# A change to a kernel

A Trainium2 kernel in raw Bass. Each change is traced through the code before it is run; then its result is given, and at the end why.

## The inputs

The reference program's inputs, by name, type and shape:

~~~text
x: float32 [3125, 256]
src: int32 [100000]
dst: int32 [100000]
node_type_24: int32 [3125]
L0_gnn_emb: float32 [24, 256]
L0_gnn_le_W1: float32 [1024, 512]
L0_gnn_le_b1: float32 [1024]
L0_gnn_ln_g: float32 [1024]
L0_gnn_ln_b: float32 [1024]
L0_gnn_le_W2: float32 [256, 1024]
L0_gnn_le_b2: float32 [256]
L0_gnn_W1: float32 [256, 256]
L0_gnn_al1: float32 [4, 64]
L0_gnn_ar1: float32 [4, 64]
L0_gnn_b1: float32 [256]
L0_gnn_W2: float32 [256, 256]
L0_gnn_al2: float32 [4, 64]
L0_gnn_ar2: float32 [4, 64]
L0_gnn_b2: float32 [256]
L0_ffn_gate_w: float32 [256, 8]
L0_ffn_gate_b: float32 [8]
L0_ffn_w1: float32 [8, 256, 1024]
L0_ffn_b1: float32 [8, 1024]
L0_ffn_w2: float32 [8, 1024, 256]
L0_ffn_b2: float32 [8, 256]
L1_gnn_W_w: float32 [256, 256]
L1_gnn_W_b: float32 [256]
L1_gnn_U_w: float32 [256, 256]
L1_gnn_U_b: float32 [256]
L1_gnn_V_w: float32 [256, 256]
L1_gnn_V_b: float32 [256]
L1_gnn_attn_l: float32 [256]
L1_gnn_attn_r: float32 [256]
L1_gnn_gamma: float32 [256]
L1_gnn_beta: float32 [256]
L1_ffn_W1: float32 [256, 1024]
L1_ffn_b1: float32 [1024]
L1_ffn_Wg: float32 [1024, 8]
L1_ffn_bg: float32 [8]
L1_ffn_Wd: float32 [8, 1024, 256]
L1_ffn_bd: float32 [8, 256]
~~~

## The kernel

This version passes the check below. Parts that the changes do not touch are left out, as marked.

~~~python
from contextlib import ExitStack
import numpy as np
import concourse.bass as bass
from concourse import mybir
F32 = mybir.dt.float32
BF16 = mybir.dt.bfloat16
I32 = mybir.dt.int32
U32 = mybir.dt.uint32
ALU = mybir.AluOpType
ACT = mybir.ActivationFunctionType
AX = mybir.AxisListType
ds = bass.ds
P = 128
N = 3125
D = 256
NB = -(-N // P)
NP = NB * P
TAIL = N - (NB - 1) * P
E = 100000
EC = -(-E // P)
ET = 4
# ... lines 22 to 34 left out
CAP = max(1, -(-5 * N // (4 * NE)))
CS = -(-CAP // P) * P
TP = P // 2
TF = CAP // P
LEFT = CAP - TF * P
QK = 3
NX = NE * CS // P
NT = -(-(N + NE * (TP - 1)) // P)
TW = D + H
SPREAD = 20.0
# ... lines 45 to 51 stand in the diff
NL = 4
CK = NB * CW
SPAN = [(0, 8), (2, 12), (6, 16), (8, 20)]
FULL = ET - 1
SPAN_AT = [NB * sum(hi - lo for lo, hi in SPAN[:j]) for j in range(ET)]
RW = SPAN_AT[FULL] + CK
CN = N + CW + 3
# ... lines 59 to 62 left out
NDC = -(-N // DC)
# ... lines 64 to 67 left out
QC = QR + QM
QB = -(-N // 32)
# ... lines 70 to 108 left out
def alloc(nc, ctx, stage=""):
    def sb(name, shape, dt=F32):
        return ctx.enter_context(nc.sbuf_tensor(stage + name, shape, dt))
    def ps(name, shape, dt=F32):
        return ctx.enter_context(nc.psum_tensor(stage + name, shape, dt))
# ... lines 114 to 120 left out
    def sem(name):
        sems.append(nc.alloc_semaphore(stage + name))
        return sems[-1]
    return sb, ps, sem
def ln_stats(nc, v, act_std, X, mv, st, rstd, s_st, s_var, s_std, eps):
    with v.Fori(0, NB) as b:
        nc.vector.bn_stats(st[:, ds(b * 6, 6)], X[:, ds(b * D, D)]).then_inc(s_st, 1)
# ... lines 128 to 141 left out
class Tables:
    def __init__(self, nc, C, A, sb, sem, p, room):
        self.nc, self.C, self.A, self.p = nc, C, A, p
# ... lines 145 to 165 left out
    def gpsimd(self):
        self.nc.gpsimd.iota(self.gidi[:, :], pattern=[[P, GC]], base=0, channel_multiplier=1).then_inc(self.s_gid, 1)
# ... lines 168 to 229 left out
def stage_sort(nc, C, A):
    with ExitStack() as ctx:
        sb, ps, sem = alloc(nc, ctx, "sort_")
# ... lines 233 to 236 left out
        cnt = sb("cnt", [P, NB]); base = sb("base", [P, NB]); tri = sb("tri", [P, P]); onesq = sb("onesq", [P, P])
# ... lines 238 to 241 left out
        s_pairs = sem("s_pairs"); s_e = sem("s_e"); s_tri = sem("s_tri"); s_cnt = sem("s_cnt"); s_base = sem("s_base"); s_v = sem("s_v")
        s_mine = sem("s_mine"); s_run = sem("s_run"); s_place = sem("s_place"); s_done = sem("s_done")
        s_cp = sem("s_cp"); s_sc = [sem(f"s_sc{k}") for k in range(2)]; s_go = sem("s_go"); s_n = sem("s_n"); s_d = sem("s_d"); s_first = sem("s_first")
        def if_unsorted(eng):
            return eng.If(eng.value_load(C.unsorted[0:1, 0:1], min_val=0, max_val=1) == 1)
        with nc.Block(no_gpsimd_drain=True) as block:
# ... lines 248 to 252 left out
            def _(gp):
                with if_unsorted(gp):
                    nc.gpsimd.iota(ei[:, :], pattern=[[1, EC]], base=0, channel_multiplier=EC).then_inc(s_e, 1)
# ... lines 256 to 260 left out
                    def scatter(c, k):
                        nc.gpsimd.tensor_copy(to[k][:, :], placei[:, ds(c, 1)]).then_inc(s_cp, 1)
                        nc.gpsimd.tensor_copy(pair[k][:, :], pairs[:, ds(c, 1), :].rearrange("p c t -> p (c t)")).then_inc(s_cp, 1)
# ... lines 264 to 275 left out
            def _(v):
                with if_unsorted(v):
                    nc.vector.memset(onesq[:, :], 1.0).then_inc(s_cnt, 1)
# ... lines 279 to 282 left out
                    nc.vector.tensor_tensor(cnt[:, :], below[:, 1:NB + 1], below[:, 0:NB], ALU.subtract).then_inc(s_cnt, 1)
# ... lines 284 to 296 left out
                    with v.Fori(0, NB) as b:
                        nc.vector.tensor_scalar(mine[:, :], blk[:, :], C.iota[:, ds(b, 1)], None, ALU.is_equal).then_inc(s_mine, 1)
# ... lines 299 to 301 left out
                        nc.vector.scalar_tensor_tensor(out=run[:, :], in0=run[:, :], scalar=base[:, ds(b, 1)], in1=mine[:, :],
# ... lines 303 to 308 left out
            def _(pe):
                with if_unsorted(pe):
                    pe.wait_ge(s_tri, 2)
                    pe.wait_ge(s_cnt, 2)
                    nc.tensor.matmul(p_base[:, 0:NB], tri[:, :], cnt[:, :], start=True, stop=True).then_inc(s_base, 1)
# ... lines 314 to 321 left out
            t = nc.tensor.matmul(p[:, m * 2 * H:(m + 1) * 2 * H], w_rows[:, kc, m * P:m * P + P], alr[:, kc, :], start=(kc == 0), stop=(kc == KC - 1))
    t.then_inc(s_done, 1)
def when_near(C, eng, want):
    return eng.If(eng.value_load(C.near[0:1, 0:1], min_val=0, max_val=1) == want)
def stage_encode_count(nc, C, A):
    with ExitStack() as ctx:
        sb, ps, sem = alloc(nc, ctx, "encode_")
# ... lines 329 to 335 stand in the diff
            sb, ps, sem = alloc(nc, early, "prep_")
            room = C.feat[:, :]
            srcs = room[:, 0:EC].bitcast(I32); dsts = room[:, EC:2 * EC].bitcast(I32); pairs = room[:, 2 * EC:4 * EC].bitcast(I32).rearrange("p (c t) -> p c t", t=2)
            falls = room[:, 4 * EC:5 * EC]; spare = room[:, 5 * EC:NB * H * HW]; st = srcs.bitcast(F32)
            prd = spare[0:CP, 0:2 * EG].bitcast(I32).rearrange("p (i e) -> p i e", i=2); ramp = spare[:, 2 * EG:2 * EG + CK].bitcast(I32); b1 = spare[0:1, 2 * EG + CK:2 * EG + CK + F]
            padpair = sb("padpair", [P, QC, 2], I32); following = sb("following", [P, 1], I32); labi = sb("labi", [NB, P], I32); labf = sb("labf", [NB, P])
            onesq = sb("onesq", [P, P]); iotai = sb("iotai", [P, P], I32); wrong = sb("wrong", [P, 1]); zcol = sb("zcol", [P, 1])
            prs = sb("prs", [CP, 2, EG], I32)
            hi = sb("hi", [CP, 2, EG], I32); d0 = sb("d0", [CP, 2]); rel = sb("rel", [CP, 2, EG]); low = sb("low", [CP, 2, EG]); key = sb("key", [CP, 2, EG])
            same = hi[:, :, 0:EG - RUN + 1].bitcast(F32); reach = sb("reach", [CP, 2, ET]); begins = sb("begins", [CP, 2, ET]); upper = sb("upper", [CP, ET]); lower = sb("lower", [CP, ET]); runs = sb("runs", [CP, 2]); bad = sb("bad", [CP, 1])
# ... lines 346 to 362 left out
            lastp = CG // 2 - 1
            lastn = E - (CG - 1) * EG
            even = CP // 16 * 16
            with nc.Block(no_gpsimd_drain=True) as block:
                @block.sync
                def _(sp):
                    by_group = [(A[name][0:CP * EG].rearrange("(p e) -> p e", e=EG), A[name][CP * EG:(CG - 1) * EG].rearrange("(p e) -> p e", e=EG)) for name in ("dst", "src")]
# ... lines 370 to 373 left out
                    for t, name, halves in ((prd, "dst", by_group[0]), (prs, "src", by_group[1])):
                        sp.dma_start(t[even:CP, 0, :], halves[0][even:CP, :]).then_inc(s_pr, 16)
                        sp.dma_start(t[even:lastp, 1, :], halves[1][even:lastp, :]).then_inc(s_pr, 16)
                        sp.dma_start(t[lastp:lastp + 1, 1, 0:lastn], A[name][(CG - 1) * EG:E].rearrange("(p e) -> p e", p=1)).then_inc(s_pr, 16)
# ... lines 378 to 401 left out
                def _(gp):
                    nc.gpsimd.memset(C.ident[:, :], 0.0).then_inc(s_pool, 1)
                    nc.gpsimd.iota(iotai[:, :], pattern=[[1, P]], base=0, channel_multiplier=0).then_inc(s_pool, 1)
# ... lines 405 to 407 left out
                    nc.gpsimd.iota(ramp, pattern=[[1, CK]], base=0, channel_multiplier=0).then_inc(s_pool, 1)
# ... lines 409 to 413 left out
                def _(v):
                    nc.vector.memset(prd[even:CP, :, :], -1).then_inc(s_z, 1)
                    nc.vector.memset(prs[even:CP, :, :], 0).then_inc(s_z, 1)
# ... lines 417 to 421 left out
                    nc.vector.memset(following[:, :], N).then_inc(s_ze, 1)
# ... lines 423 to 432 left out
                    nc.vector.tensor_copy(C.iota[:, :], iotai[:, :]).then_inc(s_c, 1)
                    nc.vector.tensor_scalar(C.bigi[:, :], C.ident[:, :], BIG, None, ALU.mult).then_inc(s_c, 1)
                    nc.vector.tensor_copy(C.identb[:, :], C.ident[:, :]).then_inc(s_c, 1)
                    nc.vector.tensor_copy(ramp16[:, :], ramp).then_inc(s_c, 1)
                    v.wait_ge(s_c, 1)
                    v.wait_ge(s_stk, 2)
                    nc.vector.tensor_copy(iotaS[:, :].rearrange("p (s n) -> p s n", n=QP)[:, :, 0:NC],
                                          C.iota[:, 0:NC].unsqueeze(1).broadcast_to([P, 3, NC])).then_inc(s_stk, 1)
# ... lines 441 to 457 left out
                    nc.vector.tensor_copy(d0i[:, :], p_m[0:1, 0:CG]).then_inc(s_v, 1)
                    v.wait_ge(s_turn, 1)
                    nc.vector.tensor_copy(keyT[:, :, :], p_k[:, :, 0:ET * CP]).then_inc(s_tab, 1)
# ... lines 461 to 463 left out
                    nc.vector.tensor_tensor(same, rel[:, :, 0:EG - RUN + 1], rel[:, :, RUN - 1:EG], ALU.is_equal).then_inc(s_bad, 1)
                    v.wait_ge(s_turn, 2)
                    nc.vector.tensor_copy(lowT[:, :, :], p_k[:, :, 0:ET * CP]).then_inc(s_tab, 1)
# ... lines 467 to 469 left out
                    nc.vector.tensor_tensor(begins[:, :, :], starts, lower[:, :].unsqueeze(1).broadcast_to([CP, 2, ET]), ALU.is_lt).then_inc(s_bad, 1)
# ... lines 471 to 474 left out
                    nc.vector.tensor_tensor(reach[:, :, :], reach[:, :, :], upper[:, :].unsqueeze(1).broadcast_to([CP, 2, ET]), ALU.is_ge).then_inc(s_bad, 1)
# ... lines 476 to 481 left out
                    nc.vector.tensor_tensor(reach[:, :, :], reach[:, :, :], runs[:, :].unsqueeze(2).broadcast_to([CP, 2, ET]), ALU.max).then_inc(s_bad, 1)
# ... lines 483 to 501 left out
                    nc.vector.tensor_scalar(ranked[:, :], C.unsorted[:, :], 0.0, None, ALU.is_equal).then_inc(s_g, 1)
                    v.wait_ge(s_g, 2)
                    nc.vector.scalar_tensor_tensor(out=C.dense_ok[:, :], in0=p_m[:, 0:1], scalar=0.0, in1=ranked[:, :], op0=ALU.is_equal, op1=ALU.mult).then_inc(s_g, 1)
# ... lines 505 to 508 left out
                def _(act):
                    act.wait_ge(s_zx, 2)
                    act.dma_start(labi[0:NB - 1, :], A["node_type_24"][0:(NB - 1) * P].rearrange("(b p) -> b p", p=P)).then_inc(s_lab, 16)
                    act.dma_start(labi[NB - 1:NB, 0:TAIL], A["node_type_24"][(NB - 1) * P:N].rearrange("(a p) -> a p", a=1)).then_inc(s_lab, 16)
                    act.dma_start(C.X[0:TAIL // 16 * 16, (NB - 1) * D:NB * D], A["x"][(NB - 1) * P:(NB - 1) * P + TAIL // 16 * 16, :]).then_inc(s_x, 16)
                    act.dma_start(C.X[TAIL // 16 * 16:TAIL, (NB - 1) * D:NB * D], A["x"][(NB - 1) * P + TAIL // 16 * 16:N, :]).then_inc(s_x, 16)
# ... lines 515 to 517 left out
                    flat = C.cnt[:, :, :].rearrange("p b d -> p (b d)").bitcast(F32)
                    cuts = [k * (words // 4) for k in range(4)] + [words]
                    for k in range(4):
                        nc.scalar.copy(flat[:, cuts[k]:cuts[k + 1]], zcol[:, 0:1].broadcast_to([P, cuts[k + 1] - cuts[k]])).then_inc(s_zero, 1)
                    act.wait_ge(s_lw, 2)
                    nc.scalar.copy(lab_w[:, :], p_u[0:ST, :, :].rearrange("p a f -> p (a f)")).then_inc(s_hi, 1)
                    for c in range(FC + 1):
                        if c == 1:
                            act.wait_ge(s_rest, 1)
                            nc.scalar.copy(lab_w[QP:2 * QP, :], part[QP:2 * QP, :]).then_inc(s_hi, 1)
                            nc.scalar.copy(lab_w[2 * QP:ST, :], part[2 * QP:ST, :]).then_inc(s_hi, 1)
                        act.wait_ge(s_p, c + 1)
                        o = w21[:, c, :] if c < FC else b21[:, :]
                        nc.scalar.copy(o, p_z[:, c % 2, 0:D + 2 * H]).then_inc(s_pc, 1)
                    ln_sqrt(nc, act, rstd, s_var, s_std)
                    act.wait_ge(s_rest, 2)
                    nc.scalar.copy(lab_w[2 * QP:ST, :], part[2 * QP:ST, :]).then_inc(s_hi, 1)
# ... lines 535 to 538 left out
                def _(pe):
                    pe.wait_ge(s_pool, 3)
                    pe.wait_ge(s_d0, 1)
                    for i in range(2):
                        t = nc.tensor.transpose(p_m[0:1, i * CP:(i + 1) * CP], d0[:, i:i + 1], C.ident[0:CP, 0:CP])
                    t.then_inc(s_d0T, 1)
                    for turn, (done, rows) in enumerate(((s_key, key), (s_low, low))):
# ... lines 546 to 550 left out
                        for i in range(2):
                            for j in range(ET):
                                t = nc.tensor.transpose(p_k[:, i, j * CP:(j + 1) * CP], rows[:, i, j * P:j * P + P], C.ident[0:CP, 0:CP])
# ... lines 554 to 565 left out
                    nc.tensor.matmul(p_m[:, 0:1], onesq[0:CP, :], bad[:, :], start=True, stop=True).then_inc(s_sum, 1)
# ... lines 567 to 569 left out
                    for c in range(FC + 1):
                        if c >= 2:
                            pe.wait_ge(s_pc, c - 1)
                        for kc in range(KC):
                            lhs = w2[:, kc, c * P:c * P + P] if c < FC else b2r[:, kc, :]
                            t = nc.tensor.matmul(p_z[:, c % 2, 0:D + 2 * H], lhs, wg[:, kc, :], start=(kc == 0), stop=(kc == KC - 1))
                        t.then_inc(s_p, 1)
# ... lines 577 to 598 stand in the diff
        def own(g, j):
            lo, hi = SPAN[j]
            at = SPAN_AT[j] + (lo * NB if j == FULL else 0)
            return R[g % NL][:, at:at + (hi - lo) * NB]
        def near_keys(j):
            return ramp16[:, SPAN[j][0] * NB:SPAN[j][1] * NB]
        def whole(g, j):
            return R[g % NL][:, SPAN_AT[j]:RW] if j == FULL else own(g, j)
        def to_count(g, j):
            lo, hi = (0, CW) if j == FULL else SPAN[j]
            return p_c[g % 2][:, lo * NB:hi * NB]
        def counted(g):
            return p_c[g % 2][:, 0:CK].rearrange("p (d b) -> p b d", b=NB)
        with nc.Block(no_gpsimd_drain=True) as block:
# ... lines 613 to 619 left out
            def _(gp):
                nc.gpsimd.tensor_scalar(back[:, :], C.iota[:, :], -1.0, None, ALU.mult).then_inc(s_back, 1)
                gp.wait_ge(s_back, 1)
                for g in range(CG):
                    if g % 3 == 0:
                        continue
                    i, p = divmod(g, CP)
                    if g >= NL:
                        gp.wait_ge(s_cnt, g - NL + 1)
                    for j in range(ET):
                        nc.gpsimd.tensor_scalar(L[g % NL][:, j, :], back[:, :], lowT[:, i, j * CP + p:j * CP + p + 1], None, ALU.is_equal).then_inc(s_Lp, 1)
            @block.vector
            def _(v):
                def one_hots(g):
# ... lines 634 to 648 stand in the diff
                        v.wait_ge(s_xT, b - 1)
                    nc.vector.tensor_scalar(oh[k][:, :], iotaS[:, :], C.lab[:, b:b + 1], None, ALU.is_equal).then_inc(s_own, 1)
                def moments(b):
                    for c in range(2):
                        v.wait_ge(s_u, b * 2 + c + 1)
                        nc.vector.bn_stats(st2[:, c, :], p_u[:, c, :]).then_inc(s_bn, 1)
                    v.wait_ge(s_bn, b * 3 + 2)
# ... lines 656 to 659 left out
                    nc.vector.tensor_scalar(sd2[:, :], mv2[:, 1:2], 1e-5, None, ALU.add).then_inc(s_var2, 1)
                def inverse(b):
                    v.wait_ge(s_sd, b + 1)
                    nc.vector.reciprocal(rs2[:, :], sd2[:, :]).then_inc(s_rs, 1)
                    v.wait_ge(s_rs, b + 1)
                    nc.vector.scalar_tensor_tensor(out=off2[:, :], in0=mv2[:, 0:1], scalar=-1.0, in1=rs2[:, :], op0=ALU.mult, op1=ALU.mult).then_inc(s_off2, 1)
                def features(b):
# ... lines 667 to 673 stand in the diff
                means = mv[:, :].rearrange("p (b t) -> p b t", t=2)[:, :, 0]
                nc.vector.scalar_tensor_tensor(out=off[:, :], in0=means, scalar=-1.0, in1=rstd[:, :], op0=ALU.mult, op1=ALU.mult).then_inc(s_off, 1)
                for b in range(3):
                    own_hot(b)
                for g in range(NL - 1):
                    one_hots(g)
                moments(0)
                inverse(0)
                for b in range(NB):
                    for j in range(per):
                        g = b * per + j
                        if g + NL - 1 < CG:
                            one_hots(g + NL - 1)
                        if g < CG:
# ... lines 688 to 690 left out
                                moments(b + 1)
                            if j == 5:
                                inverse(b + 1)
                        if j == 6:
                            features(b)
                        if j == 7 and b + 3 < NB:
# ... lines 697 to 715 stand in the diff
                    nc.scalar.activation(xn[b % 2][:, :], C.X[:, b * D:(b + 1) * D], ACT.Identity, bias=off[:, b:b + 1], scale=rstd[:, b:b + 1]).then_inc(s_xn, 1)
                def scaled(b, c):
                    if c == 0:
                        act.wait_ge(s_off2, b + 1)
                        if b >= 1:
                            act.wait_ge(s_zT, b * 2)
                    nc.scalar.activation(z[:, c * 512:c * 512 + 512], p_u[:, c, :], ACT.Identity, bias=off2[:, 0:1], scale=rs2[:, 0:1]).then_inc(s_z, 1)
                def copy_x(b):
# ... lines 724 to 726 left out
                    nc.scalar.copy(xT[b % 2][:, :], p_x[:, 0:KC * P]).then_inc(s_xTc, 1)
                    nc.scalar.copy(ohT[b % 2][:, :], p_x[0:ST, KC * P:KC * P + P]).then_inc(s_xTc, 1)
# ... lines 729 to 731 left out
                def affine(b, a):
                    if a == 0 and b >= 1:
                        act.wait_ge(s_f, b)
                    act.wait_ge(s_zT, b * 2 + a + 1)
                    for c in range(4 * a, 4 * a + 4):
                        nc.scalar.activation(zT[:, c, :], p_z[:, a, (c % 4) * P:(c % 4) * P + P], ACT.Relu, bias=bcol[:, c:c + 1], scale=gcol[:, c:c + 1]).then_inc(s_zTc, 1)
                act.wait_ge(s_w, 48)
                act.wait_ge(s_off, 1)
                normalise(0)
# ... lines 741 to 749 stand in the diff
                for b in range(NB):
                    for j in range(per):
                        g = b * per + j
                        if j == 0 and b + 1 < NB:
# ... lines 754 to 761 stand in the diff
                            scaled(b + 1, j - 5)
                        if j == 7 and b + 3 < NB:
                            normalise(b + 3)
            @block.tensor
            def _(pe):
                def count(g):
# ... lines 768 to 776 stand in the diff
                def turn_x(b):
                    k = b % 2
                    pe.wait_ge(s_xn, b + 1)
                    pe.wait_ge(s_own, b + 1)
                    if b >= 1:
                        pe.wait_ge(s_xTc, b * 2)
                    for c in range(KC):
# ... lines 784 to 831 left out
def stage_scores(nc, C, layer):
    with ExitStack() as ctx:
        sb, ps, sem = alloc(nc, ctx, f"scores{layer}_")
# ... lines 835 to 842 left out
        with nc.Block(no_gpsimd_drain=True) as block:
# ... lines 844 to 856 left out
            def _(v):
# ... lines 858 to 882 left out
                nc.vector.tensor_tensor(C.near[:, :], fits[:, :], C.dense_ok[:, :], ALU.mult).then_inc(s_v, 1)
# ... lines 884 to 886 left out
            def _(act):
                act.wait_ge(s_y, 1)
                nc.scalar.activation(rise[:, :], y[:, :, :].rearrange("p b h -> p (b h)"), ACT.Exp, scale=1.0 - SLOPE).then_inc(s_rise, 1)
                act.wait_ge(s_dd, 1)
                nc.scalar.activation(feat[:, :, HD], dd[:, :, :].rearrange("p b h -> p (b h)"), ACT.Exp).then_inc(s_e, 1)
                nc.scalar.activation(C.steep[:, :], dd[:, :, :].rearrange("p b h -> p (b h)"), ACT.Exp, scale=SLOPE - 1.0).then_inc(s_e, 1)
                act.wait_ge(s_rT, 1)
                nc.scalar.copy(riseT[:, :], p_r[0:NB * H, 0:P]).then_inc(s_rc, 1)
# ... lines 895 to 902 left out
def stage_attend_dense(nc, C, layer):
    with ExitStack() as ctx:
        sb, ps, sem = alloc(nc, ctx, f"dense{layer}_")
# ... lines 906 to 913 left out
        full, last = N // DC, N % DC
# ... lines 915 to 917 left out
        def width(c):
            return min(DC, N - c * DC)
        def blocks(c):
            return -(-width(c) // P)
        with nc.Block(no_gpsimd_drain=True) as block:
# ... lines 923 to 931 left out
            def _(v):
                with when_near(C, v, 1):
                    nc.vector.memset(C.acc[:, (NB - 1) * H * HW:NB * H * HW], 0.0).then_inc(s_pad, 1)
                    for c in range(full):
# ... lines 936 to 938 left out
                        for q in range(NB):
# ... lines 940 to 942 left out
                            for h in range(H):
                                out, rise = W[t % 3][:, h, 0:n].rearrange("p (b d) -> p b d", d=P), B[c % 2][:, 0:blocks(c), h, :]
                                count = C.cnt[:, q, c * DC:c * DC + n].rearrange("p (b d) -> p b d", d=P)
# ... lines 946 to 952 left out
                    for h in range(H):
# ... lines 954 to 958 left out
                        nc.vector.tensor_tensor(ends[h], ends[h], C.cnt[:, :, full * DC:N], ALU.mult).then_inc(s_end, 1)
            @block.scalar
            def _(act):
                with when_near(C, act, 1):
                    def take(c):
# ... lines 964 to 967 left out
                        for a in range(NQ):
                            nc.scalar.copy(part[:, a, 0:n], p_o[c % 2][:, a, 0:n]).then_inc(s_part, 1)
                    def keep(c):
                        for b in range(blocks(c)):
# ... lines 972 to 975 left out
                            for a in range(NQ):
                                lo, hi = a * MT, min(HW, (a + 1) * MT)
                                nc.scalar.copy(to[:, :, lo:hi], p_r[u % 2][0:rows, a, :].rearrange("p (h d) -> p h d", h=H)[:, :, MT - (hi - lo):MT]).then_inc(s_acc, 1)
# ... lines 979 to 983 left out
                    nc.scalar.copy(C.acc[0:last, (NB - 1) * H * HW:NB * H * HW], p_o[0][0:last, 0, 0:H * HW]).then_inc(s_rest, 1)
# ... lines 985 to 1021 left out
def stage_attend(nc, C, A, table, layer):
    with ExitStack() as ctx:
        sb, ps, sem = alloc(nc, ctx, f"attend{layer}_")
# ... lines 1025 to 1043 left out
        s_dl = sem("s_dl"); s_oh = sem("s_oh"); s_T = sem("s_T"); s_cp = sem("s_cp"); s_bc = sem("s_bc")
# ... lines 1045 to 1050 left out
        with nc.Block(no_gpsimd_drain=True) as block:
            @block.sync
            def _(sp):
                with when_near(C, sp, 0):
                    tables.sync(sp)
                    def load(g, k, i):
                        off = sp.value_load(C.gofs[0:1, ds(g, 1)], min_val=0, max_val=E)
                        sp.dma_start(ix[k][:, :, :].rearrange("p c t -> p (c t)"),
                                     C.edges[ds(off, EG), :].rearrange("(p c) t -> p (c t)", c=ET)).then_inc(s_ix[k], 16)
# ... lines 1060 to 1081 left out
            def _(v):
                with when_near(C, v, 0):
# ... lines 1084 to 1096 left out
                    def one_hot(g, k):
                        v.wait_ge(s_ix[k], i_of(g, k) + 16)
                        nc.vector.tensor_scalar(dl[k % 2][:, :], ix[k][:, :, 1], C.gbase[:, ds(g, 1)], None, ALU.subtract).then_inc(s_dl, 1)
                        v.wait_ge(s_dl, g + 1)
                        nc.vector.tensor_tensor(oh[k % 2][:, :, :], C.iota[:, :].unsqueeze(1).broadcast_to([P, ET, P]),
                                                dl[k % 2][:, :].unsqueeze(2).broadcast_to([P, ET, P]), ALU.is_equal).then_inc(s_oh, 1)
# ... lines 1103 to 1106 left out
                    def new_max(g, k, blk):
                        mxb = mx[:, ds(blk * H, H)]
                        erb = C.em[:, ds(blk * 2 * H, H)]
                        mb = C.em[:, ds(blk * 2 * H + H, H)]
# ... lines 1111 to 1136 left out
                    def accumulate(g, k, blk):
                        a = C.acc[:, ds(blk * HD4, HD4)]
# ... lines 1139 to 1144 left out
                    def block_of(g):
                        return v.value_load(C.gblk[0:1, ds(g, 1)], min_val=0, max_val=NB - 1)
# ... lines 1147 to 1167 left out
            def _(act):
                with when_near(C, act, 0):
                    def front(g, k):
                        act.wait_ge(s_T, g + 1)
                        nc.scalar.copy(ohT[k % 2][:, :], p_oT[:, :]).then_inc(s_cp, 1)
                        nc.scalar.copy(elT[k % 2][:, :], p_eT[0:H, :]).then_inc(s_cp, 1)
                        nc.scalar.activation(pen[k % 2][:, :], p_oT[:, :], ACT.Copy, bias=-1.0).then_inc(s_cp, 1)
# ... lines 1175 to 1190 left out
            def _(pe):
                with when_near(C, pe, 0):
                    tables.tensor(pe)
                    pe.wait_ge(s_sel, 2)
                    def transposes(g, k):
                        pe.wait_ge(s_oh, g + 1)
# ... lines 1197 to 1210 left out
                    def expand(g, k, blk):
                        pe.wait_ge(s_em, g + 1)
                        for j in range(ET):
                            t = nc.tensor.matmul(p_ex[:, j, :], ohT[k % 2][:, j * P:j * P + P], C.em[:, ds(blk * 2 * H, 2 * H)], start=True, stop=True)
# ... lines 1215 to 1221 left out
                    def step(g, k, last=False):
                        expand(g, k, pe.value_load(C.gblk[0:1, ds(g, 1)], min_val=0, max_val=NB - 1))
# ... lines 1224 to 1239 left out
def stage_between(nc, C, A):
    with ExitStack() as ctx:
        sb, ps, sem = alloc(nc, ctx, "between_")
# ... lines 1243 to 1252 left out
        with nc.Block(no_gpsimd_drain=True) as block:
# ... lines 1254 to 1288 left out
            def _(act):
                act.wait_ge(s_w, 64)
                for b in range(NB):
# ... lines 1292 to 1294 left out
                    for c in range(KC):
                        nc.scalar.activation(hT[b % 2][:, c * P:c * P + P], p_t[b % 2][:, c * P:c * P + P], ACT.Relu, bias=cols[:, c:c + 1]).then_inc(s_tc, 1)
# ... lines 1297 to 1319 left out
def stage_route(nc, C, A):
    with ExitStack() as ctx:
        sb, ps, sem = alloc(nc, ctx, "route_")
        bias = sb("bias2", [P, D]); den = sb("den2", [P, NB * H])
# ... lines 1324 to 1330 left out
        one = sb("one", [P, NB, NE], BF16); up = sb("up", [P, P]); upb = sb("upb", [P, P], BF16); onesq = sb("onesq2", [P, P], BF16)
# ... lines 1332 to 1339 left out
        s_xa = sem("s_xa"); s_t = sem("s_t"); s_tc = sem("s_tc"); s_l = sem("s_l"); s_lc = sem("s_lc"); s_one = sem("s_one"); s_cs = sem("s_cs")
        s_ex0 = sem("s_ex0"); s_ex1 = sem("s_ex1"); s_lane = sem("s_lane"); s_mark = sem("s_mark"); s_in = sem("s_in"); s_tab = sem("s_tab"); s_out = sem("s_out"); s_xad = sem("s_xad"); s_nil = sem("s_nil"); s_low = sem("s_low"); s_part = sem("s_part"); s_sum = sem("s_sum")
        s_fill = sem("s_fill"); s_next = sem("s_next")
        with nc.Block(no_gpsimd_drain=True) as block:
            @block.sync
            def _(sp):
                sp.dma_start(bias[:, :], A["b2"].partition_broadcast(P)).then_inc(s_w, 16)
# ... lines 1347 to 1366 left out
            def _(gp):
                nc.gpsimd.memset(C.edst[:, :], -1).then_inc(s_fill, 1)
                nc.gpsimd.memset(up[:, :], 1.0).then_inc(s_pl, 1)
                nc.gpsimd.iota(vali[:, :], pattern=[[P, NB]], base=0, channel_multiplier=1).then_inc(s_pl, 1)
# ... lines 1371 to 1379 left out
            def _(v):
# ... lines 1381 to 1388 left out
                nc.vector.tensor_scalar(val[:, :], vali[:, :], float(N), None, ALU.is_lt).then_inc(s_v, 1)
                nc.vector.tensor_copy(lo[:, :], vali[:, 0:1]).then_inc(s_nil, 1)
                nc.vector.memset(nil[:, :], 0.0).then_inc(s_nil, 1)
                nc.vector.tensor_scalar(hi[:, :], C.iota[:, 0:NB], float(-NB), None, ALU.add).then_inc(s_nil, 1)
# ... lines 1393 to 1398 left out
                def shifted(b):
                    v.wait_ge(s_e1, b + 1)
                    nc.vector.tensor_tensor(t1[b % 2][:, :], t1[b % 2][:, :], bias[:, :], ALU.add).then_inc(s_e2, 1)
# ... lines 1402 to 1442 left out
                nc.vector.tensor_scalar(ahead[:, :], C.iota[:, 0:NE], float(-NE), None, ALU.add).then_inc(s_top, 1)
                v.wait_ge(s_top, 2)
                nc.vector.tensor_tensor(ex[:, :, :], lg[:, :, :], top[:, :].unsqueeze(2).broadcast_to([P, NB, NE]), ALU.subtract).then_inc(s_ex0, 1)
                nc.vector.tensor_tensor(cand[:, :, :], lg[:, :, :], top[:, :].unsqueeze(2).broadcast_to([P, NB, NE]), ALU.is_equal).then_inc(s_top, 1)
# ... lines 1447 to 1453 left out
                nc.vector.tensor_tensor(one[:, :, :], C.iota[:, 0:NE].unsqueeze(1).broadcast_to([P, NB, NE]),
                                        ixf[:, :].unsqueeze(2).broadcast_to([P, NB, NE]), ALU.is_equal).then_inc(s_v, 1)
                v.wait_ge(s_v, 6)
                nc.vector.tensor_tensor(one[:, :, :], one[:, :, :], val[:, :].unsqueeze(2).broadcast_to([P, NB, NE]), ALU.mult).then_inc(s_one, 1)
# ... lines 1458 to 1471 left out
                nc.vector.tensor_tensor(pos3[:, :, :], pos3[:, :, :], one[:, :, :], ALU.mult).then_inc(s_v, 1)
# ... lines 1473 to 1491 left out
                nc.vector.tensor_tensor(intile[:, :, :], C.iota[:, 0:NX].unsqueeze(1).broadcast_to([P, NB, NX]),
                                        tile[:, :].unsqueeze(2).broadcast_to([P, NB, NX]), ALU.is_equal).then_inc(s_lane, 1)
# ... lines 1494 to 1508 left out
                for b in range(0, NB, 5):
                    nc.vector.tensor_tensor(inlane[:, b:b + 5, :], C.iota[:, 0:P].unsqueeze(1).broadcast_to([P, 5, P]),
                                            lane[:, b:b + 5].unsqueeze(2).broadcast_to([P, 5, P]), ALU.is_equal).then_inc(s_in, 1)
# ... lines 1512 to 1524 left out
            def _(act):
                for b in range(NB + 1):
# ... lines 1527 to 1529 left out
                    if b >= 1:
# ... lines 1531 to 1533 left out
                        nc.scalar.copy(xT[(b - 1) % 2][:, :], p_t[(b - 1) % 2][:, 0:KC * P]).then_inc(s_tc, 1)
# ... lines 1535 to 1538 left out
                nc.scalar.activation(marks[:, :, 1, :], intile[:, :, :], ACT.Copy, scale=lo[:, 0:1]).then_inc(s_low, 1)
            @block.tensor
            def _(pe):
# ... lines 1542 to 1559 left out
                pe.wait_ge(s_one, 1)
                o = one[:, :, :].rearrange("p b e -> p (b e)")
# ... lines 1562 to 1574 left out
def stage_experts(nc, C, A):
    with ExitStack() as ctx:
        sb, ps, sem = alloc(nc, ctx, "experts_")
# ... lines 1578 to 1597 left out
        s_base = sem("s_base"); s_q = sem("s_q"); s_cnt = sem("s_cnt"); s_b = sem("s_b"); s_tot = sem("s_tot")
        s_edge0 = sem("s_edge0"); s_ix = sem("s_ix"); s_ixg = sem("s_ixg"); s_dl = sem("s_dl"); s_m = sem("s_m"); s_where = sem("s_where"); s_mixed = sem("s_mixed"); s_b3 = sem("s_b3"); s_bs = sem("s_bs")
        b3 = sb("b3", [1, 3 * D]); b3m = sb("b3m", [1, 3 * D], BF16)
        def load_quarter(eng, q, s_ix):
            off = eng.value_load(edge0i[0:1, q:q + 1], min_val=0, max_val=E)
            eng.dma_start(C.ixq[:, q, :, :].rearrange("p c t -> p (c t)"),
                          C.edges[ds(off, P * QR), :].rearrange("(p c) t -> p (c t)", c=QR)).then_inc(s_ix, 16)
        with nc.Block(no_gpsimd_drain=True) as block:
# ... lines 1606 to 1631 left out
            def _(gp):
                nc.gpsimd.iota(basei[:, :], pattern=[[P // H, QN]], base=0, channel_multiplier=0).then_inc(s_base, 1)
                nc.gpsimd.iota(sloti[:, :], pattern=[[0, 1]], base=0, channel_multiplier=1).then_inc(s_base, 1)
                def load_x(e):
# ... lines 1636 to 1638 left out
                    for t in range(TS):
                        n = e * CS // P + t
                        gp.indirect_dma_start(out=xi[k][:, t, :], out_offset=None, in_=C.xa_d[:, :],
                                              in_offset=bass.IndirectOffsetOnAxis(ap=C.ewhere[:, n:n + 1], axis=0), bounds_check=N - 1, oob_is_err=False).then_inc(s_x[k], 16)
# ... lines 1643 to 1668 left out
            def _(v):
                nc.vector.memset(onesq[:, :], 1.0).then_inc(s_q, 1)
                def boundaries():
# ... lines 1672 to 1676 left out
                    nc.vector.tensor_scalar(relb[:, :], C.iota[:, 0:QN + 1], q0[:, 0:1], None, ALU.subtract).then_inc(s_b, 1)
                    v.wait_ge(s_b, 3)
                    for k in range(QK + 2):
                        if k >= 2:
                            v.wait_ge(s_cnt, k - 1)
                        nc.vector.tensor_scalar(junk[k % 2][:, :], rel[:, :], float(k), 0.0, ALU.is_ge, ALU.add, accum_out=nk[:, k:k + 1]).then_inc(s_cnt, 1)
                    v.wait_ge(s_cnt, QK + 2)
# ... lines 1684 to 1696 left out
                    nc.vector.tensor_scalar(ranked[:, :], C.unsorted[:, :], 0.0, None, ALU.is_equal).then_inc(s_q, 1)
                    v.wait_ge(s_q, 4)
                def starts():
                    v.wait_ge(s_tot, 1)
                    nc.vector.tensor_scalar(edge0[:, :], p_q[:, 0:QN + 1], -1.0, float(E), ALU.mult, ALU.add).then_inc(s_q, 1)
                    nc.vector.scalar_tensor_tensor(out=ok[:, :], in0=p_q[:, QN + 1:QN + 2], scalar=0.0, in1=ranked[:, :], op0=ALU.is_equal, op1=ALU.mult).then_inc(s_q, 1)
# ... lines 1703 to 1761 left out
                def shared(p, bias, share, out, w):
                    done, n = tiles[0] + 1, 6 * tiles[0]
                    tiles[0] += 1
                    nc.vector.tensor_tensor(y[0:w, :], p, bias, ALU.add).then_inc(s_yc, 1)
# ... lines 1766 to 1769 left out
                    nc.vector.tensor_scalar(fin[0:w, :], y[0:w, :], 0.0, 0.0, ALU.mult, ALU.is_equal).then_inc(s_guard, 1)
                    nc.vector.tensor_tensor(real[0:w, :], y[0:w, :], y[0:w, :], ALU.is_equal).then_inc(s_guard, 1)
# ... lines 1772 to 1797 left out
            def _(act):
                for e in range(NE):
                    act.wait_ge(s_t, e + 1)
                    nc.scalar.copy(xT[:, :, :], p_t[:, :, 0:CAP]).then_inc(s_tc, 1)
                    for c in range(FC):
                        act.wait_ge(s_h, e * FC + c + 1)
                        nc.scalar.activation(hT[:, c, :], p_h[:, c % 2, 0:CAP], ACT.Relu, bias=b1[:, e, c:c + 1]).then_inc(s_hc, 1)
# ... lines 1805 to 1850 left out
def stage_gated_in(nc, C, A):
    with ExitStack() as ctx:
        sb, ps, sem = alloc(nc, ctx, "gated_in_")
        w3 = sb("w3", [P, KC, 3 * D]); al = sb("al", [P, D]); ar = sb("ar", [P, D]); onesS = sb("onesSg", [ST, P], BF16)
        yb = [sb(f"yb{k}", [P, D]) for k in range(4)]
        st = sb("st", [P, NB * 6]); mv = sb("mv", [P, NB * 2]); rstd = sb("rstd", [P, NB]); off = sb("off", [P, NB]); s_off = sem("s_off")
# ... lines 1857 to 1864 left out
        s_one = sem("s_one"); s_xn = sem("s_xn"); s_t = sem("s_t"); s_tc = sem("s_tc"); s_a = sem("s_a"); s_row = sem("s_row"); s_x = sem("s_x")
# ... lines 1866 to 1868 left out
        with nc.Block(no_gpsimd_drain=True) as block:
            @block.sync
            def _(sp):
# ... lines 1872 to 1878 left out
                def back(b, k):
                    sp.wait_ge(s_row, b * 3 + 1)
                    sp.wait_ge(s_pass, b * 2 + 2)
                    sp.dma_start(C.tab3[ds(b * P, P), :], row[k][:, :]).then_inc(s_rowd[k], 16)
# ... lines 1883 to 2034 left out
def stage_strips(nc, C, A):
    with ExitStack() as ctx:
        sb, ps, sem = alloc(nc, ctx, "strips_")
# ... lines 2038 to 2083 left out
        def each_step(group, tail):
# ... lines 2085 to 2090 left out
            last, one, two = NB - 1, QC, 2 * QC
# ... lines 2092 to 2390 left out
        sb, ps, sem = alloc(nc, ctx, "gated_")
        C.acc3 = C.Wd[:, 0:NB * 2 * D]; C.wr3 = sb("wr3", [P, NB * 3 * D], BF16)
        C.ix = sb("ixall", [P, NG * ET, 2], I32); C.dl = sb("dlall", [P, NG * ET])
# ... lines 2394 to 2561 left out
        sb, ps, sem = alloc(nc, ctx, "gate_")
# ... lines 2563 to 2743 left out
def stage_dense(nc, C, A, out):
    with ExitStack() as ctx:
        sb, ps, sem = alloc(nc, ctx, "dense_")
# ... lines 2747 to 2750 left out
        one = sb("one", [P, NB, NE], BF16); tot = sb("tot", [P, NB, NE]); run = sb("run", [P, NE, NB]); pos3 = sb("pos3", [P, NB, NE])
# ... lines 2752 to 2985 left out
def build(nc, A, out):
    C = Consts()
    C.edge_rows = P * EC + P * QC
    def dram(name, shape, dt=F32):
        return nc.dram_tensor(name, shape, dt, kind="Internal").ap()
    C.edges = dram("edges_d", (C.edge_rows, 2), I32)
    C.gtab_d = dram("gtab_d", (2, GC * P), I32)
    C.tab1 = dram("tab1_d", (NP, TW))
    C.tab2 = dram("tab2_d", (NP, TW))
    C.tab3 = dram("tab3_d", (NP, 2 * D))
    C.rise_d = dram("rise_d", (NB * H, P))
    C.u_d = dram("u_d", (NP, D))
    C.wr_d = dram("wr_d", (3, NP, D), BF16)
    C.hx_d = dram("hx_d", (NP, F + D))
    C.dlr_d = dram("dlr_d", (NB * QC * H, P), BF16)
    C.agg_d = dram("agg_d", (NP, 2 * D))
    C.xa_d = dram("xa_d", (NP, D))
    C.ffn_out = dram("ffn_out_d", (NE * CAP, D))
    with ExitStack() as ctx:
        sb, ps, sem = alloc(nc, ctx)
        C.X = sb("X", [P, NB * D])
        C.ident = sb("ident", [P, P]); C.bigi = sb("bigi", [P, P], BF16); C.identb = sb("identb", [P, P], BF16); C.iota = sb("iota", [P, P]); C.lab = sb("lab", [P, NB])
        C.gofs = sb("gofs", [1, GC * P], I32); C.gblk = sb("gblk_r", [1, GC * P], I32)
        C.gblkb = sb("gblkb", [P, GC * P], I32); C.gbase = sb("gbase", [P, GC * P])
        C.kept = sb("kept", [P, NB]); C.back = sb("back", [P, NB], I32)
        C.unsorted = sb("unsorted", [P, 1], I32); C.even = sb("even", [P, 1], I32)
        with ExitStack() as first:
# ... lines 3013 to 3016 left out
            C.near = sb("near", [P, 1], I32); C.dense_ok = sb("dense_ok", [P, 1])
            C.feat = sb("feat", [P, NB * H * HW])
            counts = ExitStack()
            C.cnt = counts.enter_context(nc.sbuf_tensor("cnt", [P, NB, CN], U8, side="right"))
# ... lines 3021 to 3037 left out
            bias = ExitStack()
            C.b3S = bias.enter_context(nc.sbuf_tensor("b3S", [ST, 3 * D], BF16, side="right"))
            ahead = ExitStack()
            def early(name, shape, dt=F32):
                return ahead.enter_context(nc.sbuf_tensor(name, shape, dt, side="right"))
# ... lines 3043 to 3046 left out
        sb, ps, sem = alloc(nc, ctx)
        C.lg = sb("lg", [P, NB, NE]); C.hrow = sb("hrow", [P, F]); C.s_rows = sem("s_rows")
# ... lines 3049 to 3096 left out
~~~

## The check

Each version is built for the chip and then run in the instruction-level simulator with its race detector on. The run must end, and the outputs must be finite and agree with the reference within bounds. A version can fail by a data race, a semaphore race, a deadlock, NaN or inf, wrong values, a read of memory that it has not written, or a refusal by the build. The simulator fills memory that was never written with NaN and refuses most reads of bytes that still belong to an earlier tile.

## Change 1, to the kernel above

~~~diff
--- before.py
+++ after.py
@@ -45,7 +45,7 @@
 DM = D + 2
 GW = D + 1
 U8 = mybir.dt.uint8
-U16 = mybir.dt.uint16
+F16 = mybir.dt.float16
 CG = -(-E // EG)
 CP = CG // 2
 CW = 20
@@ -329,7 +329,7 @@
         w1 = sb("w1", [P, KC, F]); w21 = sb("w21", [P, FC, D + 2 * H]); b21 = sb("b21", [P, D + 2 * H]); lab_w = sb("lab_w", [ST, F], BF16)
         gcol = sb("gcol", [P, FC]); bcol = sb("bcol", [P, FC]); iotaS = sb("iotaS", [P, ST])
         mv = sb("mv", [P, NB * 2]); rstd = sb("rstd", [P, NB])
-        d0i = sb("d0i", [1, CG], I32); keyT = sb("keyT", [P, 2, ET * CP]); lowT = sb("lowT", [P, 2, ET * CP]); ramp16 = sb("ramp16", [P, CK], U16)
+        d0i = sb("d0i", [1, CG], I32); keyT = sb("keyT", [P, 2, ET * CP]); lowT = sb("lowT", [P, 2, ET * CP]); ramp16 = sb("ramp16", [P, CK], F16)
         s_w = sem("s_w")
         words = NB * CN // 4
         with ExitStack() as early:
@@ -577,22 +577,21 @@
                     pe.wait_ge(s_d, 4)
                     nc.tensor.matmul(p_m[:, 256:257], onesq[:, :], wrong[:, :], start=True, stop=True).then_inc(s_sum, 1)
         sb, ps, sem = alloc(nc, ctx, "mix_")
-        one = sb("one", [P, 1])
         xn = [sb(f"xn{k}", [P, D]) for k in range(2)]
         oh = [sb(f"ohl{k}", [P, ST]) for k in range(2)]
         xT = [sb(f"xT{k}", [P, KC * P]) for k in range(2)]
         ohT = [sb(f"ohlT{k}", [ST, P], BF16) for k in range(2)]
         st2 = sb("st2", [P, 2, 6]); mv2 = sb("mv2", [P, 2]); sd2 = sb("sd2", [P, 1]); rs2 = sb("rs2", [P, 1]); off2 = sb("off2", [P, 1]); off = sb("off", [P, NB])
         z = sb("z", [P, F]); zT = sb("zT", [P, FC, P]); back = sb("back", [P, P])
-        L = [sb(f"L{k}", [P, ET, P], BF16) for k in range(NL)]; away = [sb(f"away{k}", [P, ET, P], BF16) for k in range(2)]
+        L = [sb(f"L{k}", [P, ET, P], BF16) for k in range(NL)]; iob = sb("iob", [P, P], BF16)
         R = [sb(f"R{k}", [P, RW], BF16) for k in range(NL)]
         p_x = ps("p_x", [P, 512]); p_u = ps("p_u", [P, 2, 512]); p_z = ps("p_z", [P, 2, 512]); p_f = ps("p_f", [P, 512])
         p_c = [ps(f"p_c{k}", [P, 512]) for k in range(2)]
-        s_clear = sem("s_clear"); s_one = sem("s_one"); s_off = sem("s_off"); s_own = sem("s_own"); s_off2 = sem("s_off2")
+        s_clear = sem("s_clear"); s_off = sem("s_off"); s_own = sem("s_own"); s_off2 = sem("s_off2")
         s_xn = sem("s_xn"); s_xT = sem("s_xT"); s_xTc = sem("s_xTc"); s_u = sem("s_u"); s_bn = sem("s_bn"); s_var2 = sem("s_var2")
         s_sd = sem("s_sd"); s_rs = sem("s_rs"); s_z = sem("s_z"); s_zT = sem("s_zT"); s_zTc = sem("s_zTc")
         s_f = sem("s_f"); s_row = sem("s_row"); s_rowd = sem("s_rowd")
-        s_oh = sem("s_oh"); s_cnt = sem("s_cnt"); s_add = sem("s_add"); s_away = sem("s_away"); s_L = sem("s_L"); s_back = sem("s_back"); s_Lp = sem("s_Lp")
+        s_oh = sem("s_oh"); s_cnt = sem("s_cnt"); s_add = sem("s_add"); s_away = sem("s_away"); s_put = sem("s_put"); s_L = sem("s_L"); s_back = sem("s_back"); s_iob = sem("s_iob"); s_Lp = sem("s_Lp")
         feat = C.feat[:, :].rearrange("p (b h d) -> p b h d", h=H, d=HW)
         per = -(-CG // NB)
         order = [FULL] + list(range(FULL))
@@ -634,15 +633,19 @@
                     i, p = divmod(g, CP)
                     if g >= NL:
                         v.wait_ge(s_cnt, g - NL + 1)
+                    if g % 3 == 0:
+                        for j in range(ET):
+                            nc.vector.tensor_scalar(L[g % NL][:, j, :], iob[:, :], lowT[:, i, j * CP + p:j * CP + p + 1], None, ALU.is_equal).then_inc(s_L, 1)
                     for j in order:
                         nc.vector.tensor_scalar(own(g, j), near_keys(j), keyT[:, i, j * CP + p:j * CP + p + 1], None, ALU.is_equal).then_inc(s_oh, 1)
                 def add(g):
                     at = v.value_load(d0i[0:1, g:g + 1], min_val=0, max_val=N - 1)
-                    a = C.cnt[:, :, ds(at, CW)]
+                    a = C.cnt[:, :, ds(at, 1)].rearrange("p b d -> p (b d)")
                     v.wait_ge(s_cnt, g + 1)
                     if g > 0:
                         v.wait_ge(s_add, g)
-                    nc.vector.tensor_tensor(a, a, counted(g), ALU.add).then_inc(s_add, 1)
+                        v.wait_ge(s_put, g)
+                    nc.vector.tensor_tensor(a, a, counted(g)[:, :, 0], ALU.add).then_inc(s_add, 1)
                 def own_hot(b):
                     k = b % 2
                     if b >= 2:
@@ -667,7 +670,8 @@
                     v.wait_ge(s_f, b + 1)
                     nc.vector.tensor_tensor(feat[:, b, :, 0:HD], p_f[:, 0:D].rearrange("p (h d) -> p h d", h=H), b21[:, 0:D].rearrange("p (h d) -> p h d", h=H), ALU.add).then_inc(s_row, 1)
                     nc.vector.tensor_tensor(C.ler[:, b * 2 * H:(b + 1) * 2 * H], p_f[:, D:D + 2 * H], b21[:, D:D + 2 * H], ALU.add).then_inc(s_row, 1)
-                nc.vector.memset(one[:, :], 1.0).then_inc(s_one, 1)
+                nc.vector.tensor_scalar(iob[:, :], C.iota[:, :], -1.0, None, ALU.mult).then_inc(s_iob, 1)
+                v.wait_ge(s_iob, 1)
                 for k in range(NL):
                     nc.vector.memset(R[k][:, SPAN_AT[FULL]:RW], 0.0).then_inc(s_clear, 1)
                 v.wait_ge(s_clear, NL)
@@ -697,19 +701,12 @@
                             own_hot(b + 3)
             @block.scalar
             def _(act):
-                def near(g):
-                    if g % 3:
-                        return
-                    i, p = divmod(g, CP)
-                    k = g // 3 % 2
-                    if g >= 6:
-                        act.wait_ge(s_L, g // 3 - 1)
-                    for j in range(ET):
-                        nc.scalar.activation(away[k][:, j, :], C.iota[:, :], ACT.Abs, bias=lowT[:, i, j * CP + p:j * CP + p + 1]).then_inc(s_away, 1)
-                    act.wait_ge(s_away, (g // 3 + 1) * ET)
-                    if g >= NL:
-                        act.wait_ge(s_cnt, g - NL + 1)
-                    nc.scalar.activation(L[g % NL][:, :, :], away[k][:, :, :], ACT.Relu, bias=one[:, 0:1], scale=-1.0).then_inc(s_L, 1)
+                def put(g):
+                    at = act.value_load(d0i[0:1, g:g + 1], min_val=0, max_val=N - 1)
+                    act.wait_ge(s_cnt, g + 1)
+                    if g > 0:
+                        act.wait_ge(s_put, g)
+                    nc.scalar.copy(C.cnt[:, :, ds(at + 1, CW - 1)], counted(g)[:, :, 1:CW]).then_inc(s_put, 1)
                 def normalise(b):
                     if b >= 2:
                         act.wait_ge(s_xT, b - 1)
@@ -741,9 +738,6 @@
                 normalise(1)
                 copy_x(0)
                 normalise(2)
-                act.wait_ge(s_one, 1)
-                for g in range(NL - 1):
-                    near(g)
                 root(0)
                 scaled(0, 0)
                 scaled(0, 1)
@@ -754,8 +748,8 @@
                             copy_x(b + 1)
                         if j < 2:
                             affine(b, j)
-                        if g + NL - 1 < CG:
-                            near(g + NL - 1)
+                        if g < CG:
+                            put(g)
                         if j == 4 and b + 1 < NB:
                             root(b + 1)
                         if j in (5, 6) and b + 1 < NB:
@@ -768,9 +762,10 @@
                     if g >= CG:
                         return
                     pe.wait_ge(s_oh, (g + 1) * ET)
-                    pe.wait_ge(s_Lp if g % 3 else s_L, (g - g // 3) * ET if g % 3 else g // 3 + 1)
+                    pe.wait_ge(s_Lp if g % 3 else s_L, (g - g // 3) * ET if g % 3 else (g // 3 + 1) * ET)
                     if g >= 2:
                         pe.wait_ge(s_add, g - 1)
+                        pe.wait_ge(s_put, g - 1)
                     for j in order:
                         t = nc.tensor.matmul(to_count(g, j), L[g % NL][:, j, :], whole(g, j), start=(j == FULL), stop=(j == order[-1]))
                     t.then_inc(s_cnt, 1)
~~~

### Trace

1. Hunks in order.
- Constants: `U16` is replaced by `F16`.
- `ramp16` [P, CK] becomes fp16.
- Allocations: `one`, `away` and `s_one` go; `iob` [P, P] bf16, `s_put` and `s_iob` come.
- Vector `one_hots`: for `g % 3 == 0` VectorE writes `L[g % NL]`, four increments of `s_L`. `add` touches only column `ds(at, 1)` of `C.cnt`, reads `counted(g)[:, :, 0]` and gains `v.wait_ge(s_put, g)`.
- Vector prologue: `iob` is written from `C.iota`, with a wait on `s_iob`.
- Scalar: `near` is replaced by `put`, which copies `counted(g)[:, :, 1:CW]` from `p_c[g % 2]` into `C.cnt[:, :, ds(at + 1, CW - 1)]`.
- Scalar prologue: the `s_one` wait and the `near` calls go.
- Scalar loop: `put(g)` for `g < CG`.
- PE `count`: the `s_L` target becomes `(g // 3 + 1) * ET`, and `pe.wait_ge(s_put, g - 1)` is added.

2. Numbers. NB = 25, CW = 20, CK = 500, ET = 4, NL = 4. The line for EG is left out; `rearrange("(p c) t -> p (c t)", c=ET)` over EG rows and `rows[:, i, j * P:j * P + P]` fit EG = 512, so CG = 196, CP = 98, per = 8. Each `p_c[k]` is [P, 512] fp32, 2 KiB per partition, which is one whole bank. `counted(g)` covers its columns 0 to 499 as `(d b)`, on all 128 partitions.

3. fp16 `ramp16`. It is filled by `nc.vector.tensor_copy(ramp16[:, :], ramp)` with values 0 to 499. Is any value rounded? fp16 holds integers exactly up to 2048, so `is_equal` against `keyT` gives the same bits as before. The name `U16` has no printed use left.

4. `iob`. It holds -0 to -127, exact in bf16, which has 8 significant bits. It is written before the first `one_hots`, and `v.wait_ge(s_iob, 1)` orders the read on the same engine. The old form was relu(1 − |iota + low|), which is 1 where low = −iota for integer low. The new `is_equal(iob, low)` is the same one-hot and has the form of the GpSimd line with `back`. `lowT` is an fp32 [P, 1] pointer scalar in SBUF, a legal operand.

5. `L` slots and `s_L`. VectorE writes `L[g % 4]` after `v.wait_ge(s_cnt, g - NL + 1)`. For g = 6 the slot is 2, last read by count(2), and the wait is `s_cnt >= 3`, which count(2) produces. PE targets: g = 0 needs 4, g = 3 needs 8, g = 99 needs 136, g = 195 needs 264. VectorE increments 4 for each of the 66 multiples of 3 in 0 to 195, total 264. The counts agree and only VectorE increments `s_L`.

6. Waits removed with `near`: `s_L`, `s_away`, `s_cnt`, and `s_one` in the prologue. They guarded `away`, `one` and ScalarE's write of `L`, all of which are gone. `s_away` stays allocated with no printed use.

7. Deadlock? count(g) needs `s_put >= g - 1`, so put(g − 2); put(g) needs `s_cnt >= g + 1`, so count(g); add(g) needs put(g − 1). For g = 0: count(0), then put(0) and add(0). For g = 2: count(2) waits put(0) and add(0). Among these three the waits all point to a lower g or to the same g's count, so no cycle forms. ScalarE's other waits (`s_zT`, `s_off2`) depend on PE's interleave, and those PE lines are left out.

8. The PSUM reads of one group. The writer is count(g), whose last matmul does `t.then_inc(s_cnt, 1)`. The readers are:
- VectorE: `v.wait_ge(s_cnt, g + 1)`, `s_add >= g`, `s_put >= g`, then `tensor_tensor(a, a, counted(g)[:, :, 0], ALU.add)`, which reads columns 0 to 24 of `p_c[g % 2]`.
- ScalarE: `act.wait_ge(s_cnt, g + 1)`, `s_put >= g`, then the copy of `counted(g)[:, :, 1:CW]`, which reads columns 25 to 499 of the same bank.

Does anything order add(g) against put(g)? For g = 0 both `if g > 0` blocks are skipped, so each waits only for `s_cnt >= 1`. For g = 100, add waits `s_put >= 100`, met by put(99), not put(100), and put(100) waits on no semaphore of add. For g = 195 the same holds, on `p_c[1]`. The call to `add` sits in lines left out, but `put` as printed has no `s_add` wait, and the ScalarE prologue waits (`s_var2`-type chains) come from VectorE work issued before add(0). The Trainium skill, PSUM — Partial Sum Buffer, states that two different engines on one bank and quadrant at once collide, a ScalarE read with a VectorE read included, even at disjoint columns. The two reads share bank and all four quadrants and are unordered: a PSUM bank conflict from g = 0.

9. `C.cnt` in SBUF. add(g) reads and writes column at(g); put(g + 1) writes columns at(g+1) + 1 to at(g+1) + 19. With ascending starts these are disjoint, but the offsets are loaded at run time, and put(g + 1) waits for put(g) and for count(g + 1), which waits `s_add >= g`, that is add(g − 1). Nothing in `s_cnt`, `s_add` or `s_put` orders add(g) with put(g + 1). put(g − 1) before add(g) is closed by `v.wait_ge(s_put, g)`. The zeroing of `C.cnt` was done by ScalarE in the previous block.

10. Values. `put` overwrites where the old code added. With sorted destinations, group g shares only its first destination at(g) with earlier groups, and column at(g) is still added. Columns above it were either zero or written as zero counts by an earlier put, so overwriting is right. About 512 edges over 32 per node spans near 16 destinations, inside the 20-column window. For unsorted input `dense_ok` is 0 and the counts are not the path taken. No value fault follows from the printed lines.

11. Legality and bounds. `at + 1` with 19 columns ends at most at N − 1 + 1 + 19 = 3144, inside CN = 3148. ScalarE now loads `d0i`, written in the previous block. It writes uint8 into SBUF at a register offset; a 1-byte type may start anywhere. Whether a ScalarE copy may convert fp32 to uint8, the Trainium skill does not say. The rearrange of a width-1 dynamic slice to `p (b d)` rests on the builder. SBUF use shrinks: two `away` tiles of 1 KiB go, 256 B of `iob` comes.

12. Weighing. The unordered VectorE and ScalarE reads of `p_c[g % 2]` in step 8 exist on every schedule, first at g = 0, and rank first. The unordered add(g) and put(g + 1) on `C.cnt` rank second, as they depend on loaded offsets, and would be the same class. A build refusal of the new slices is possible but not shown by any printed line. The forecast is a failure by a race on the PSUM bank of `p_c`.

Verdict before the run: it fails with a data race (chance of passing: 17 in 100).

### Result

The version failed with a data race.

~~~text
PsumBankConflict: PSUM bank conflict (core 0): DVE READ(mix_p_c0) and the earlier Activation READ(mix_p_c0) both use PSUM bank 6, partitions 0-31, and nothing orders them: the earlier instruction is Activation instruction #38 and engine DVE is only synchronized with Activation instructions through #30.
Prior Instruction I-5785 : ACT TensorCopy out=[dt.uint8@cnt_set:R[Activation_tmp_5786][[78700, 128], [3148, 25], [1, 19]]] in=[dt.float32@mix_p_c0_set+25:[[512, 128], [1, 25], [25, 19]]]  update:S[mix_s_put]++1
Current Instruction I-1176 : DVE TensorTensor out=[dt.uint8@cnt_set:R[DVE_tmp_1177][[78700, 128], [3148, 25]]] in=[dt.uint8@cnt_set:R[DVE_tmp_1177][[78700, 128], [3148, 25]], dt.float32@mix_p_c0_set:[[512, 128], [1, 25]]] op=AluOpType.add  update:S[mix_s_add]++1
~~~

## Trying a fix

Step 8 found it. The earlier Activation instruction #38, I-5785, is `put` reading `mix_p_c0` from +25; DVE I-1176 is `add` reading its first 25 columns. Both use bank 6, and DVE is synchronized only through #30. `put(g)` must follow `add(g)`, which also closes step 9.

~~~diff
--- before.py
+++ after.py
@@ -705,4 +705,5 @@
                     at = act.value_load(d0i[0:1, g:g + 1], min_val=0, max_val=N - 1)
                     act.wait_ge(s_cnt, g + 1)
+                    act.wait_ge(s_add, g + 1)
                     if g > 0:
                         act.wait_ge(s_put, g)
~~~

The order becomes add(0), put(0), add(1), put(1): `add(g)` already waits for `s_put >= g`. Bank reads and `C.cnt` writes are then ordered, and the next `s_add` increment follows the wait. The new risk is a deadlock: `add(g)` must need nothing that ScalarE issues after `put(g)`. The printed order of `moments`, `inverse` and `root` suggests none, but the call of `add` and PE's interleave are left out. A value fault could also still be hidden. Chance of passing: 82 in 100.

The patched version passed the check.

The run confirms that the added `act.wait_ge(s_add, g + 1)` ends the reported conflict and causes no deadlock in this run; the patched version was not run on a chip. The patch cures the fault: one bank's two readers now take turns. It gives up the overlap of `add(g)` with `put(g)` and with `put(g + 1)`, and both halves of the split update stay. The "must" in the try is too strict: an `add(g)` that waits for `put(g)` would also keep the bank reads apart, but it would leave `add(g)` and `put(g + 1)` of step 9 without an order from these semaphores. The forecast's deadlock argument was partly a guess at left-out lines, as it said.

## Why change 1 failed

The rule comes from the message and from the Trainium skill, PSUM — Partial Sum Buffer: two engines on one bank and quadrant at the same time collide, read against read included, even at disjoint columns. Before the change VectorE was the only reader of `p_c`, and PE waited for `s_add` before rewriting a bank. A chip would be harmed: that page reports a collision error and wrong read data when the reads overlap.

The trace in hindsight. Step 8 decided it and holds. Step 2 inferred EG = 512 from printed uses, since its own line is left out; steps 7 and 8 relied on unprinted PE lines and the unprinted call of `add`; step 10 assumed sorted input. The build accepted the ScalarE fp32 to uint8 copy and the width-1 slice, and the patched version keeps both lines and agreed with the reference, which settles step 11's doubts for the build and the simulator. Step 9's concern, `add(g)` unordered with `put(g + 1)` on `C.cnt`, was not shown by any run to be a fault; in the patched version the same wait closes it, since `put(g + 1)` waits for `s_add >= g + 2`.

To carry over. When the evacuation of a PSUM tile is split between ScalarE and VectorE, check whether both read the same bank and quadrant and whether a semaphore orders one read after the other; a shared wait on the matmul and disjoint columns do not keep them apart.
